# A change to a kernel

A Trainium2 kernel in raw Bass. Each change is traced through the code before it is run; then its result is given, and at the end why.

## The inputs

The reference program's inputs, by name, type and shape:

~~~text
x: float32 [4, 1024, 512]
cond_1024: float32 [4, 512]
mask_BxS_bf1: bool [4, 1024]
L0_cond_torus_dist: float32 [1, 1024, 1024]
L0_cond_ln1_g: float32 [512]
L0_cond_ln1_b: float32 [512]
L0_cond_Wqkv: float32 [512, 1536]
L0_cond_Wout: float32 [512, 512]
L0_cond_torus_scale: float32 [16]
L0_cond_ln2_g: float32 [512]
L0_cond_ln2_b: float32 [512]
L0_cond_W1: float32 [512, 2048]
L0_cond_b1: float32 [2048]
L0_cond_W2: float32 [2048, 512]
L0_cond_b2: float32 [512]
L0_cond_Wt: float32 [512, 1024]
L0_cond_bt: float32 [1024]
L1_cond_g1: float32 [512]
L1_cond_w_ada1: float32 [1024, 512]
L1_cond_b_ada1: float32 [1024]
L1_cond_w_qkv: float32 [1536, 512]
L1_cond_b_qkv: float32 [1536]
L1_cond_w_proj: float32 [512, 512]
L1_cond_b_proj: float32 [512]
L1_cond_g2: float32 [512]
L1_cond_w_ada2: float32 [1024, 512]
L1_cond_b_ada2: float32 [1024]
L1_cond_w_fc1: float32 [2048, 512]
L1_cond_b_fc1: float32 [2048]
L1_cond_w_fc2: float32 [512, 2048]
L1_cond_b_fc2: float32 [512]
~~~

## The kernel

This version passes the check below. Parts that the changes do not touch are left out, as marked.

~~~python
from contextlib import ExitStack
import concourse.bass as bass
from concourse import mybir
F32, F32R, BF16, F16, U8 = mybir.dt.float32, mybir.dt.float32r, mybir.dt.bfloat16, mybir.dt.float16, mybir.dt.uint8
ACT, ALU, AX = mybir.ActivationFunctionType, mybir.AluOpType, mybir.AxisListType
P = 128
B, L, D, H, F = 4, 1024, 512, 16, 2048
HD = D // H
T = B * L
DC, FC, LT = D // P, F // P, L // P
BLK = 512
NBLK, TPB = T // BLK, BLK // P
# ... lines 13 to 21 left out
    def up(self, by=1):
        self.n += by
        return self.h, by
class Engine:
    def __init__(self, e, own):
        self.e, self.own, self.seen = e, own, {}
    def wait_ge(self, sem, value):
        value += sem.base
        if value > self.seen.get(sem, 0):
            self.e.wait_ge(sem.h, value)
            self.seen[sem] = value
# ... lines 33 to 36 left out
        self.bufs, self.n, self.freed, self.at = bufs, 0, [()] * len(bufs), {}
# ... lines 38 to 43 left out
        self.at[key] = self.bufs[k]
# ... lines 45 to 47 left out
        self.bufs, self.sems, self.n, self.freed, self.at = bufs, sems, 0, [()] * len(bufs), {}
# ... lines 49 to 54 left out
        self.at[key] = self.bufs[k], self.sems[k], self.sems[k].n - self.sems[k].base + 16 * n_dma
# ... lines 56 to 64 left out
        k, before = i % len(self.bufs), i // len(self.bufs)
# ... lines 66 to 78 left out
        self.sp = Engine(nc.sync, self.new_sem())
# ... lines 80 to 84 left out
        self.K, self.nc, self.name, self.sems, self.n = K, K.nc, name, [], 0
# ... lines 86 to 110 left out
def load_table(nc, index):
    nc.scalar.add_instruction(mybir.InstLoadActFuncSet(name=nc.get_next_instruction_name(), engine=mybir.EngineType.Activation,
                                                       act_func_set_id=index, ins=[], outs=[]))
def stage_qkv0(K):
    nc, a, pe, dve, act, pool, sp = K.nc, K.a, K.pe, K.dve, K.act, K.pool, K.sp
    with Stage(K, "A") as S:
# ... lines 117 to 144 left out
        def sync_program():
# ... lines 146 to 154 left out
            for i in range(NBLK):
                if i + 2 < NBLK:
                    load_x(i + 2)
                for j in range(2 * DC):
# ... lines 159 to 161 left out
                    for n, part in enumerate(("hi", "lo")):
                        nc.sync.dma_start(K.qk_s[w, part][c * P:(c + 1) * P, i * BLK:(i + 1) * BLK],
# ... lines 164 to 215 left out
        def modulate(i):
# ... lines 217 to 219 left out
            for c in range(DC):
                act.wait_ge(s_turned, DC * i + c + 1)
                nc.scalar.activation(hT[:, c, :], ps_r.at["turned", i, c][:], ACT.Identity, bias=K.B0[:, c, b:b + 1],
# ... lines 223 to 255 left out
            dve.wait_ge(s_pow, i + 1)
            nc.vector.tensor_tensor(t_, r, r, ALU.mult).then_inc(*dve.own.up())
            dve.settle()
            nc.vector.tensor_tensor(t_, t_, v, ALU.mult).then_inc(*dve.own.up())
            dve.settle()
            nc.vector.tensor_scalar(t_, t_, -0.5, 1.5, ALU.mult, ALU.add).then_inc(*dve.own.up())
            dve.settle()
            nc.vector.tensor_tensor(r, r, t_, ALU.mult).then_inc(*dve.own.up())
            dve.settle()
            for t in range(TPB):
                op = nc.vector.tensor_scalar(x[:, t, :], x[:, t, :], mv[:, t, 0:1], wk[i % 2][:, 1, t:t + 1], ALU.subtract, ALU.mult)
            op.then_inc(*s_x.up())
        def low_half(i):
            dve.wait_ge(s_hi, i + 1)
            if i >= 2:
                dve.wait_ge(s_mm, (2 * DC + TPB) * (i - 1))
            nc.vector.tensor_tensor(lo[i % 2][:], hT[:], hi[i % 2][:], ALU.subtract).then_inc(*s_lo.up())
        def vector_program():
            dve.wait_ge(s_ident, 1)
            nc.vector.tensor_copy(K.identb[:], K.ident[:]).then_inc(*dve.own.up())
            stats(0)
            normalise(0)
            w_split_lo(0)
            dve.wait_ge(s_const, 16 * N_CONST)
            dve.wait_ge(s_cond, 1)
            nc.vector.tensor_tensor(tp[:], pt[:], btT[:].unsqueeze(2).to_broadcast([P, 2 * DC, B]), ALU.add).then_inc(*dve.own.up())
            dve.settle()
            nc.vector.tensor_scalar(tp[:, 0:DC, :], tp[:, 0:DC, :], 1.0, None, ALU.add).then_inc(*dve.own.up())
            dve.settle()
            nc.vector.tensor_tensor(K.G0[:], tp[:, 0:DC, :], l1g[:].unsqueeze(2).to_broadcast([P, DC, B]), ALU.mult)
            nc.vector.tensor_tensor(K.B0[:], tp[:, 0:DC, :], l1b[:].unsqueeze(2).to_broadcast([P, DC, B]), ALU.mult).then_inc(*dve.own.up())
            dve.settle()
            nc.vector.tensor_tensor(K.B0[:], K.B0[:], tp[:, DC:, :], ALU.add).then_inc(*s_mod.up())
            nc.vector.tensor_scalar(K.cpad[:], mkr8[:], -NEG, NEG, ALU.mult, ALU.add).then_inc(*dve.own.up())
            low_half(0)
            w_split_lo(1)
            w_split_lo(2)
            for i in range(NBLK):
                for j in range(2 * DC):
                    sg = qst.bufs[(2 * DC * i + j) % len(qst.bufs)]
                    dve.wait_ge(s_qhi, 2 * DC * i + j + 1)
                    nc.vector.scalar_tensor_tensor(sg[:, 1, :], ps_r.at["mm", i, j][:], -INV_SQRT_HD if j < DC else 1.0, sg[:, 0, :],
                                                   ALU.mult, ALU.subtract).then_inc(*s_qlo.up())
                    if i + 1 < NBLK and j == 1:
                        stats(i + 1)
                    if i + 1 < NBLK and j == 3:
                        normalise(i + 1)
                if i + 1 < NBLK:
                    low_half(i + 1)
        def gpsimd_program():
            nc.gpsimd.memset(K.ident[:], 0.0).then_inc(*pool.own.up())
            nc.gpsimd.memset(K.ones[:], 1.0)
            nc.gpsimd.memset(K.mhalf[:], -0.5)
            nc.gpsimd.memset(K.round[:], ROUND).then_inc(*pool.own.up())
            pool.settle()
            nc.gpsimd.affine_select(out=K.ident[:], in_=K.ident[:], compare_op=ALU.not_equal, fill=1.0, base=0,
                                    pattern=[[-1, P]], channel_multiplier=1).then_inc(*s_ident.up())
            for i in range(NBLK):
                pool.wait_ge(s_var, i + 1)
                nc.gpsimd.tensor_tensor(wk[i % 2][:, 1, :], wk[i % 2][:, 0, :], K.mhalf[:], ALU.pow).then_inc(*s_pow.up())
                pool.wait_ge(s_hT, DC * (i + 1))
                if i >= 2:
                    pool.wait_ge(s_mm, (2 * DC + TPB) * (i - 1))
                nc.gpsimd.tensor_scalar(hi[i % 2][:], hT[:], 1.0, 1.0, ALU.mult, ALU.mult).then_inc(*s_hi.up())
        sync_program()
        tensor_program()
        scalar_program()
        vector_program()
        gpsimd_program()
PAIR, GRP = 2, 4
QW = L // 4
HALF = LT // 2
N_HEADS = B * H
N_PAIRS = N_HEADS // PAIR
N_TILES = N_HEADS * LT
def stage_attention(K, lay):
    nc, a, pe, dve, act, pool, sp = K.nc, K.a, K.pe, K.dve, K.act, K.pool, K.sp
    bias = lay == 0
    rows_s = 3 * HD + (1 if bias else 0)
    V_LAG = 4 + LT
# ... lines 336 to 342 stand in the diff
        pT = [S.sb(f"PT{n_}{i}", [P, LT, L]) for i in range(2)]
        mn = [S.sb(f"mn{n_}{i}", [P, LT]) for i in range(3)]
        sums = [S.sb(f"sm{n_}{i}", [P, LT]) for i in range(5)]
        ov = [S.sb(f"ov{n_}{i}", [P, QW]) for i in range(2)]
        og = S.stores("og" + n_, 2, [P, LT, GRP * HD])
        sp_r = S.ps_ring(f"sp{n_}", 2, [P, L])
        pt_r = S.ps_ring(f"pt{n_}", 3, [P, HALF, P])
        po = S.ps(f"po{n_}", [P, QW])
        s_score, s_min, s_exp, s_turn, s_pv, s_ov, s_ovT, s_rec, s_out = (S.sem() for _ in range(9))
        s_cp_act, s_cp_dve = S.sem(), S.sem()
        if bias:
            dist = S.sb("dist", [P, LT, L])
            s_dist = [S.sem() for _ in range(LT)]
            bt = [S.sb(f"biastile{i}", [P, L]) for i in range(2)]
            s_bias, s_one = S.sem(), S.sem()
        n_act = [0]
        for s in range(N_TILES):
            for g in range(2):
                n_act.append(n_act[-1] + by_act[(2 * s + g) % len(by_act)])
        def copied(s, g):
            u = 2 * s + g
            return (s_cp_act, n_act[u + 1]) if by_act[u % len(by_act)] else (s_cp_dve, u + 1 - n_act[u + 1])
        def load_pair(p):
            b, h = p // (H // PAIR), p % (H // PAIR) * PAIR
# ... lines 367 to 381 stand in the diff
            b, h = divmod(g * GRP, H)
            buf, s = og.of(g)
# ... lines 384 to 391 stand in the diff
                    nc.sync.dma_start(dist[:, t, :], a["dist"][t * P:(t + 1) * P, :]).then_inc(*s_dist[t].up(16))
            load_pair(1)
            stored = 0
            for p in range(2, N_PAIRS):
                if p >= 2 * stored + 6:
                    store_group(stored)
                    stored += 1
                load_pair(p)
            for g in range(stored, N_HEADS // GRP):
                store_group(g)
            og.done(sp)
        def score(s):
# ... lines 404 to 409 stand in the diff
                                      ks[0:rows_s, j, g * BLK:(g + 1) * BLK], start=True, stop=True)
            op.then_inc(*s_score.up())
        def turn_output(n):
            ps = pt_r.take(pe, ("out", n), (s_out, n + 1))
            pe.wait_ge(s_ov, n + 1)
            for i in range(QW // P):
                op = nc.tensor.transpose(ps[:, i, :], ov[n % 2][:, i * P:(i + 1) * P], K.ident[:])
            op.then_inc(*s_ovT.up())
        def times_v(s):
            n, kb = divmod(s, LT)
            p, j = divmod(n, PAIR)
            v = v_l.ready(pe, p)
            for t in range(LT - 2, LT):
                for g in range(2):
                    pe.wait_ge(*copied(n * LT + t, g))
            if kb == 0:
                pe.wait_ge(s_ov, n)
            for g in range(4):
                op = nc.tensor.matmul(po[g * HD:(g + 1) * HD, :], v[:, kb, j * HD:(j + 1) * HD],
                                      pT[n % 2][:, kb, g * QW:(g + 1) * QW], start=kb == 0, stop=kb == LT - 1)
            if kb == LT - 1:
                op.then_inc(*s_pv.up())
        def turn(s):
            sn = sn_b[s % 5]
            pe.wait_ge(s_exp, s + 1)
            for g in range(2):
                ps = pt_r.take(pe, ("turn", s, g), copied(s, g))
                for i in range(HALF):
                    op = nc.tensor.transpose(ps[:, i, :], sn[:, (g * HALF + i) * P:(g * HALF + i + 1) * P], K.ident[:])
                op.then_inc(*s_turn.up())
        def tensor_program():
            for s in range(0, N_TILES + V_LAG + 4, 2):
                if s < N_TILES:
                    score(s)
                    score(s + 1)
                n, t = divmod(s - V_LAG - LT - 2, LT)
                if 0 <= s - 4 < N_TILES:
                    turn(s - 4)
                if n >= 0 and t == 0:
                    turn_output(n)
                if 0 <= s - V_LAG < N_TILES:
                    times_v(s - V_LAG)
                    times_v(s - V_LAG + 1)
                if 0 <= s - 4 < N_TILES:
                    turn(s - 3)
        def copy_turned(s, g, engine):
            n, t = divmod(s, LT)
            if by_act[(2 * s + g) % len(by_act)] != (engine is act):
                return
            if n >= 2:
                engine.wait_ge(s_pv, n - 1)
            engine.wait_ge(s_turn, 2 * s + g + 1)
            dst, src = pT[n % 2][:, g * HALF:(g + 1) * HALF, t * P:(t + 1) * P], pt_r.at["turn", s, g][:]
            if engine is act:
                nc.scalar.activation(dst, src, ACT.Copy).then_inc(*s_cp_act.up())
            else:
                nc.vector.tensor_copy(dst, src).then_inc(*s_cp_dve.up())
        def exponential(s):
            n, t = divmod(s, LT)
            if t == 0 and n >= 5:
                act.wait_ge(s_out, n - 4)
            act.wait_ge(s_min, s + 1)
            sn = sn_b[s % 5]
# ... lines 473 to 478 stand in the diff
                    if 0 <= s - 2 < N_TILES:
                        exponential(s - 2 + i)
                    if n >= 0 and t == 0 and i == 0:
                        act.wait_ge(s_pv, n + 1)
                        if n >= 2:
                            act.wait_ge(s_ovT, n - 1)
                        nc.scalar.activation(ov[n % 2][:], po[:], ACT.Copy).then_inc(*s_ov.up())
                    if 0 <= s - 4 < N_TILES:
                        for g in range(2):
                            copy_turned(s - 4 + i, g, act)
        def minimum(s):
            n, t = divmod(s, LT)
            sn = sn_b[s % 5]
            if s >= 5:
                dve.wait_ge(s_turn, 2 * (s - 4))
            if t == 0 and n >= 3:
                dve.wait_ge(s_exp, (n - 2) * LT)
            dve.wait_ge(s_score, s + 1)
            m = mn[n % 3][:, t:t + 1]
            if bias:
                dve.wait_ge(s_bias, s + 1)
                nc.vector.tensor_tensor_reduce(sn[:], sp_r.at[s][:], bt[s % 2][:], 1.0, 3.4e38, ALU.add, ALU.min, m).then_inc(*s_min.up())
            else:
                nc.vector.tensor_scalar(sn[:], sp_r.at[s][:], 1.0, None, ALU.mult, ALU.min, m).then_inc(*s_min.up())
        def output(n):
            b, h = divmod(n, H)
            buf = og.room(dve, n // GRP)
            two = QW // P
            sm, ps = sums[n % 5], pt_r.at["out", n]
            dve.wait_ge(s_rec, n + 1)
            dve.wait_ge(s_ovT, n + 1)
            hc = slice(h % GRP * HD, (h % GRP + 1) * HD)
            for i in range(two):
                op = nc.vector.tensor_tensor(buf[:].rearrange("p (g i) d -> p i g d", i=two)[:, i, :, hc],
                                             ps[:, i, :].rearrange("p (g d) -> p g d", d=HD),
                                             sm[:].rearrange("p (g i) -> p i g", i=two)[:, i, :].unsqueeze(2).to_broadcast([P, LT // two, HD]),
                                             ALU.mult)
            op.then_inc(*s_out.up())
        def vector_program():
            for s in range(0, N_TILES + V_LAG + 4, 2):
                n, t = divmod(s - V_LAG - LT, LT)
                for i in range(2):
                    if s < N_TILES:
                        minimum(s + i)
                    if n >= 0 and t == 0 and i == 0:
                        dve.wait_ge(s_exp, (n + 1) * LT)
                        nc.vector.reciprocal(sums[n % 5][:], sums[n % 5][:]).then_inc(*s_rec.up())
                    if 0 <= s - 4 < N_TILES:
                        for g in range(2):
                            copy_turned(s - 4 + i, g, dve)
                n, t = divmod(s - V_LAG - LT - 2, LT)
                if n >= 0 and t == 0:
                    output(n)
        def gpsimd_program():
            if not bias:
                return
            for i in range(3):
                op = nc.gpsimd.memset(qs_l.bufs[i][96:97, :, :].bitcast(F32), 1.0)
            op.then_inc(*s_one.up())
            for s in range(N_TILES):
                n, t = divmod(s, LT)
                pool.wait_ge(s_dist[t], 16)
                if s >= 2:
                    pool.wait_ge(s_min, s - 1)
                nc.gpsimd.tensor_scalar(bt[s % 2][:], dist[:, t, :], K.ascale[:, n % H:n % H + 1], 1.0, ALU.mult, ALU.mult).then_inc(*s_bias.up())
        sync_program()
        tensor_program()
        vector_program()
        scalar_program()
        gpsimd_program()
def stage_attention1(K):
    nc, a, pe, dve, act, pool, sp = K.nc, K.a, K.pe, K.dve, K.act, K.pool, K.sp
    ROWS = 3 * HD
    NW, TAIL = N_TILES // 4, 7
    with Stage(K, "T1") as S:
        load_table(nc, 6)
        qs_l, ks_l = S.loads("QS1", 3, [P, PAIR, L], F32R), S.loads("KS1", 3, [P, PAIR, L], F32R)
        v_l = S.loads("Vp1", 4, [P, LT, PAIR * HD])
        pT = [S.sb(f"PT1{i}", [P, LT, L]) for i in range(2)]
        two = [S.sb(f"two1{i}", [P, L]) for i in range(6)]
        mn, mm = [S.sb(f"mn1{i}", [P, LT]) for i in range(2)], [S.sb(f"mm1{i}", [P, 2, LT], F32R) for i in range(2)]
        mr = [S.sb(f"mr1{i}", [2 * LT, P]) for i in range(2)]
        ov = [S.sb(f"ov1{i}", [P, 2 * QW]) for i in range(2)]
        rec = [S.sb(f"rec1{i}", [P, 2, 4]) for i in range(2)]
        og = S.stores("og1", 2, [P, LT, GRP * HD])
        ps_r = S.ps_ring("s1", 2, [P, L])
        pst_r = S.ps_ring("st1", 3, [P, BLK])
        po = S.ps("po1", [P, 2 * QW])
        s_neg, s_score, s_min, s_mm, s_mt, s_mr, s_st, s_exp, s_two, s_pv, s_sum = (S.sem() for _ in range(11))
        s_row = [S.sem() for _ in range(2)]
        s_ov, s_turn, s_rec, s_out = (S.sem() for _ in range(4))
        def load_pair(p):
            b, h = p // (H // PAIR), p % (H // PAIR) * PAIR
            def part(w, half):
                return K.qk_s[w, half][h * HD:(h + PAIR) * HD, b * L:(b + 1) * L].rearrange("(j p) t -> p j t", p=HD)
            last = 2 * (p + 1) * PAIR * LT
            qs, s_q = qs_l.take(sp, p, 3, (s_st, last))
            ks, s_k = ks_l.take(sp, p, 3, (s_st, last))
            for n, (qp, kp) in enumerate((("hi", "hi"), ("hi", "lo"), ("lo", "hi"))):
                rows = slice(n * HD, (n + 1) * HD)
                nc.sync.dma_start(qs[rows, :, :].bitcast(F32), part("q", qp)).then_inc(*s_q.up(16))
                nc.sync.dma_start(ks[rows, :, :].bitcast(F32), part("k", kp)).then_inc(*s_k.up(16))
            v, s_v = v_l.take(sp, p, 1, (s_pv, (p + 1) * PAIR * LT))
            nc.sync.dma_start(v[:], K.v_s[b * L:(b + 1) * L, h * HD:(h + PAIR) * HD].rearrange("(t p) d -> p t d", p=P)).then_inc(*s_v.up(16))
        def store_group(g):
            b, h = divmod(g * GRP, H)
            buf, s = og.of(g)
            sp.wait_ge(s_out, (g + 1) * GRP)
            nc.sync.dma_start(K.o_s[b * L:(b + 1) * L, h * HD:(h + GRP) * HD].rearrange("(t p) d -> p t d", p=P), buf[:]).then_inc(*s.up(16))
        def rows_to_queries(n):
            p, j = divmod(n, PAIR)
            sp.wait_ge(s_mr, n + 1)
            for half in range(2):
                nc.sync.dma_start(qs_l.at[p][0][ROWS + half:ROWS + half + 1, j, :].bitcast(F32).rearrange("o (t p) -> o t p", p=P),
                                  mr[n % 2][half * LT:(half + 1) * LT, :]).then_inc(*s_row[n % 2].up(16))
        def sync_program():
            load_pair(0)
            load_pair(1)
            load_pair(2)
            for n in range(N_HEADS):
                rows_to_queries(n)
                g, k = divmod(n - 7, GRP)
                if k == 0 and g >= 0:
                    store_group(g)
                p, k = divmod(n + 4, PAIR)
                if k == 0 and 3 <= p < N_PAIRS:
                    load_pair(p)
            for g in range(N_HEADS // GRP - 1, N_HEADS // GRP):
                store_group(g)
            og.done(sp)
        def score(u):
            n, t = divmod(u, LT)
            p, j = divmod(n, PAIR)
            qs, ks = qs_l.ready(pe, p), ks_l.ready(pe, p)
            ps = ps_r.take(pe, u, (s_min, u + 1))
            for g in range(L // BLK):
                op = nc.tensor.matmul(ps[:, g * BLK:(g + 1) * BLK], qs[0:ROWS, j, t * P:(t + 1) * P],
                                      ks[0:ROWS, j, g * BLK:(g + 1) * BLK], start=True, stop=True)
            op.then_inc(*s_score.up())
        def score_turned(u, g):
            n, kb = divmod(u, LT)
            p, j = divmod(n, PAIR)
# ... lines 621 to 771 left out
SHAPE = {"qkv": (D, 3 * D), "proj": (D, D), "fc1": (D, F), "fc2": (F, D), "ada1": (D, 2 * D), "ada2": (D, 2 * D)}
TERN_ORDER = ((4, "ada1"), (5, "ada2"), (0, "qkv"), (1, "proj"), (2, "fc1"), (3, "fc2"))
CH = 2 * D
def pieces(n):
    rows, cols = SHAPE[n]
    wide = CH if cols % CH == 0 else D
    tall = CH // wide
    return [(slice(c * P, (c + tall) * P), slice(n0, n0 + wide), wide)
            for c in range(0, rows // P, tall) for n0 in range(0, cols, wide)]
def stage_mlp0(K):
    nc, a, pe, dve, act, pool, sp = K.nc, K.a, K.pe, K.dve, K.act, K.pool, K.sp
# ... lines 783 to 800 left out
def stage_outproj(K, load_w, hf, s_hf):
    nc, a, pe, dve, act, pool, sp = K.nc, K.a, K.pe, K.dve, K.act, K.pool, K.sp
    with Stage(K, "C") as S:
# ... lines 804 to 898 left out
        def affine(i):
# ... lines 900 to 902 left out
            for c in range(DC):
                op = nc.scalar.activation(buf[:, c, :], px_r.at[i][:, c * P:(c + 1) * P], ACT.Identity,
                                          bias=b2[:, c:c + 1], scale=g2[:, c:c + 1])
# ... lines 906 to 969 left out
def stage_fc0(K, load_w, w1_l, w2_l, s_w1l, s_w2l, hf, s_hf):
    nc, a, pe, dve, act, pool, sp = K.nc, K.a, K.pe, K.dve, K.act, K.pool, K.sp
    LAG = 2
    with Stage(K, "M") as S:
# ... lines 974 to 1007 left out
        at = {}
# ... lines 1009 to 1017 left out
        def sync_work(kind, i, n, c, piece):
# ... lines 1019 to 1029 left out
            rows, cols, wide = piece
            buf, s = raw.take(sp, (kind, n, c), 1, (s_raw, at[kind, n, c] + 1))
            nc.sync.dma_start(buf[:].rearrange("p (c n) -> p c n", n=wide), a[SRC[n]][rows, cols].rearrange("(c p) n -> p c n", p=P)).then_inc(*s.up(16))
# ... lines 1033 to 1035 left out
        def sync_store(kind, i, n, c, piece):
            if kind != "tern" or n.startswith("ada"):
                return
            rows, cols, wide = piece
# ... lines 1040 to 1042 left out
            nc.sync.dma_start(K.tern_s[n][rows, cols].rearrange("(c p) n -> p c n", p=P),
                              buf[:].rearrange("p (c n) -> p c n", n=wide)).then_inc(*s.up(16))
        def sync_program():
# ... lines 1046 to 1051 left out
            for u in range(N_STEP):
# ... lines 1053 to 1070 left out
                if f == 8:
                    for t in range(TPB):
                        rows = rows_of(i, t)
                        x, s = x_l.take(sp, (i, t), 1, (s_xst[t], 16 * (i + 1)), (s_xb, TPB * i + t + 1))
                        nc.sync.dma_start(x[:], K.x1_s[rows, :]).then_inc(*s.up(16))
# ... lines 1076 to 1189 left out
        def scalar_program():
# ... lines 1191 to 1195 left out
            for u in range(N_STEP):
# ... lines 1197 to 1204 left out
                nc.scalar.activation(gf[u % 2][:], pf_r.at[u][:], ACT.Gelu_apprx_tanh, bias=b1T[:, f:f + 1]).then_inc(*s_gf.up())
# ... lines 1206 to 1209 left out
        def vector_work(kind, i, n, c, piece):
# ... lines 1211 to 1220 left out
            elif kind == "mean":
                rows, cols = SHAPE[n]
# ... lines 1223 to 1226 left out
                nc.vector.tensor_scalar(w, w, 1.0 / (rows * cols), Q_EPS, ALU.mult, ALU.max).then_inc(*dve.own.up())
# ... lines 1228 to 1320 left out
def bias_rows(K, S, name, n, s_raw, s_split, s_row):
    nc, dve, sp = K.nc, K.dve, K.sp
    rows, rest = S.sb("brow" + name, [P, n], BF16), S.sb("brest" + name, [6, n])
# ... lines 1324 to 1326 left out
    def split():
        nc.vector.memset(rows[:], 0.0).then_inc(*dve.own.up())
        dve.settle()
        dve.wait_ge(s_raw, 16)
        nc.vector.tensor_copy(rows[0:6, :], rest[:]).then_inc(*dve.own.up())
        dve.settle()
        nc.vector.tensor_tensor(rest[:], rest[:], rows[0:6, :], ALU.subtract).then_inc(*dve.own.up())
# ... lines 1334 to 1337 left out
    def place():
        sp.wait_ge(s_split, 1)
        for row, (_, piece) in enumerate(PIECES):
            if piece:
                nc.sync.dma_start(rows[row:row + 1, :], (None, second, third)[piece][row:row + 1, :]).then_inc(*s_row.up(16))
    return rows, load, split, place
# ... lines 1344 to 1355 left out
    nc, sp = K.nc, K.sp
# ... lines 1357 to 1366 left out
def stage_qkv1(K):
    nc, a, pe, dve, act, pool, sp = K.nc, K.a, K.pe, K.dve, K.act, K.pool, K.sp
    with Stage(K, "D") as S:
# ... lines 1370 to 1396 left out
        def sync_program():
# ... lines 1398 to 1405 left out
            for s in range(NT + TAIL):
# ... lines 1407 to 1409 left out
                if 0 <= i < NT:
# ... lines 1411 to 1413 left out
                    if i % TPB == TPB - 1:
                        cols = slice(i // TPB * BLK, (i // TPB + 1) * BLK)
                        for w in "qk":
                            buf, sem = st[w].of(i // TPB)
                            sp.wait_ge(s_lo[w], i + 1)
                            for n, part in enumerate(("hi", "lo")):
                                nc.sync.dma_start(K.qk_s[w, part][:, cols].rearrange("(c p) t -> p c t", p=P),
# ... lines 1421 to 1466 left out
        def round_x(i):
# ... lines 1468 to 1470 left out
            nc.scalar.activation(jx[i % 2][:], xn[i % 4][:], ACT.Identity, scale=col(i, 8), bias=K.round[:]).then_inc(*s_jx.up())
# ... lines 1472 to 1589 left out
def stage_mlp1(K):
    nc, a, pe, dve, act, pool, sp = K.nc, K.a, K.pe, K.dve, K.act, K.pool, K.sp
    with Stage(K, "F") as S:
# ... lines 1593 to 1620 left out
        def load_tile(i):
            rows = slice(i * P, (i + 1) * P)
            o, s = o_l.take(sp, i, 1, (s_oq, i + 1))
            nc.sync.dma_start(o[:], K.o_s[rows, :]).then_inc(*s.up(16))
            x, s = x_l.take(sp, i, 1, (s_x3, i + 1))
            nc.sync.dma_start(x[:], K.x2b_s[rows, :]).then_inc(*s.up(16))
# ... lines 1627 to 1715 left out
        def round_o(i):
# ... lines 1717 to 1720 left out
            nc.scalar.activation(oq[i % 2][:], o_l.at[i][0][:], ACT.Identity, scale=col(i, 1), bias=off[:, 0:1]).then_inc(*s_oq.up())
        def copy_oT(i):
# ... lines 1723 to 1725 left out
            nc.scalar.activation(oT[i % 2][:], po[:, 0:D].bitcast(F16).rearrange("p (c q) -> p c q", q=P), ACT.Identity,
                                 bias=off[:, 1:2]).then_inc(*s_oT.up())
# ... lines 1728 to 1731 left out
        def round_x(i):
# ... lines 1733 to 1735 left out
            nc.scalar.activation(xq[i % 2][:], xn[i % 3][:], ACT.Identity, scale=col(i, 8), bias=off[:, 0:1]).then_inc(*s_xq.up())
        def copy_xT(i):
# ... lines 1738 to 1740 left out
            nc.scalar.activation(xT[i % 2][:, 0:DC, :], px[:, 0:D].bitcast(F16).rearrange("p (c q) -> p c q", q=P), ACT.Identity,
                                 bias=off[:, 1:2]).then_inc(*s_xT.up())
# ... lines 1743 to 1748 left out
        def round_h(i):
            act.wait_ge(s_sh, i + 1)
            act.wait_ge(s_gb, i + 1)
            nc.scalar.activation(h[i % 3][:], h[i % 3][:], ACT.Identity, scale=col(i, 13), bias=K.round[:]).then_inc(*s_jh.up())
# ... lines 1753 to 1911 left out
def build_program(nc, a, out):
    top = ExitStack()
    with top:
        K = Kernel(nc, top, a, out)
        def scratch(name, shape, dt=F32):
            return nc.dram_tensor(name, shape, dt, kind="Internal").ap()
        K.qk_s = {(w, p): scratch(f"s_{w}{p}", (D, T)) for w in "qk" for p in ("hi", "lo")}
        K.v_s, K.o_s = scratch("s_v", (T, D)), scratch("s_o", (T, D))
        K.x1_s, K.x2_s, K.x2b_s = (scratch("s_" + n, (T, D)) for n in ("x1", "x2", "x2b"))
        K.h2_s = scratch("s_h2", (D, T))
        K.tern_s = {n: scratch("s_t" + n, SHAPE[n], BF16) for n in ("qkv", "proj", "fc1", "fc2")}
        K.emb_s = {i: scratch(f"s_emb{i}", (B, 2, D)) for i in (1, 2)}
        sb = lambda name, shape, dt=F32: top.enter_context(nc.sbuf_tensor(name, shape, dt))
        K.ident, K.identb, K.ones = sb("ident", [P, P]), sb("identb", [P, P], BF16), sb("ones", [P, P])
        K.G0, K.B0, K.ascale = sb("G0", [P, DC, B]), sb("B0", [P, DC, B]), sb("ascale", [P, H])
        K.cpad, K.mhalf = sb("cpad", [B, L], F32R), sb("mhalf", [P, TPB])
        K.round, K.wmean = sb("round", [P, 1]), sb("wmean", [P, 6])
# ... lines 1929 to 1956 left out
~~~

## The check

Each version is built for the chip and then run in the instruction-level simulator with its race detector on. The run must end, and the outputs must be finite and agree with the reference within bounds. A version can fail by a data race, a semaphore race, a deadlock, NaN or inf, wrong values, a read of memory that it has not written, or a refusal by the build. The simulator fills memory that was never written with NaN and refuses most reads of bytes that still belong to an earlier tile.

## Change 1, to the kernel above

~~~diff
--- before.py
+++ after.py
@@ -336,7 +336,6 @@
     by_act = (True, False, True, False) * 3 + (True, False, True, True)
     with Stage(K, f"T{lay}") as S:
         n_ = f"{lay}"
-        load_table(nc, 6)
         qs_l, ks_l = S.loads("QS" + n_, 3, [P, PAIR, L], F32R), S.loads("KS" + n_, 3, [P, PAIR, L], F32R)
         v_l = S.loads("Vp" + n_, 4, [P, LT, PAIR * HD])
         sn_b = [S.sb(f"Sn{n_}{i}", [P, L]) for i in range(5)]
@@ -367,15 +366,16 @@
             def part(w, half):
                 return K.qk_s[w, half][h * HD:(h + PAIR) * HD, b * L:(b + 1) * L].rearrange("(j p) t -> p j t", p=HD)
             last_tile = (p + 1) * PAIR * LT
+            k_queue = nc.scalar if p == 0 else nc.sync
             qs, s_q = qs_l.take(sp, p, 3, (s_score, last_tile))
             ks, s_k = ks_l.take(sp, p, 3 + (PAIR if bias else 0), (s_score, last_tile))
             for n, (qp, kp) in enumerate((("hi", "hi"), ("hi", "lo"), ("lo", "hi"))):
                 rows = slice(n * HD, (n + 1) * HD)
                 nc.sync.dma_start(qs[rows, :, :].bitcast(F32), part("q", qp)).then_inc(*s_q.up(16))
-                nc.sync.dma_start(ks[rows, :, :].bitcast(F32), part("k", kp)).then_inc(*s_k.up(16))
+                k_queue.dma_start(ks[rows, :, :].bitcast(F32), part("k", kp)).then_inc(*s_k.up(16))
             if bias:
                 for j in range(PAIR):
-                    nc.sync.dma_start(ks[96:97, j, :].bitcast(F32), K.cpad[b:b + 1, :].bitcast(F32)).then_inc(*s_k.up(16))
+                    k_queue.dma_start(ks[96:97, j, :].bitcast(F32), K.cpad[b:b + 1, :].bitcast(F32)).then_inc(*s_k.up(16))
             v, s_v = v_l.take(sp, p, 1, (s_pv, (p + 1) * PAIR))
             nc.sync.dma_start(v[:], K.v_s[b * L:(b + 1) * L, h * HD:(h + PAIR) * HD].rearrange("(t p) d -> p t d", p=P)).then_inc(*s_v.up(16))
         def store_group(g):
@@ -384,8 +384,6 @@
             sp.wait_ge(s_out, (g + 1) * GRP)
             nc.sync.dma_start(K.o_s[b * L:(b + 1) * L, h * HD:(h + GRP) * HD].rearrange("(t p) d -> p t d", p=P), buf[:]).then_inc(*s.up(16))
         def sync_program():
-            if bias:
-                sp.wait_ge(s_one, 1)
             load_pair(0)
             if bias:
                 for t in range(LT):
@@ -404,6 +402,8 @@
             n, t = divmod(s, LT)
             p, j = divmod(n, PAIR)
             qs, ks = qs_l.ready(pe, p), ks_l.ready(pe, p)
+            if bias:
+                pe.wait_ge(s_one, 1)
             ps = sp_r.take(pe, s, (s_min, s + 1))
             for g in range(L // BLK):
                 op = nc.tensor.matmul(ps[:, g * BLK:(g + 1) * BLK], qs[0:rows_s, j, t * P:(t + 1) * P],
@@ -473,6 +473,7 @@
             nc.scalar.activation(sn[:], sn[:], ACT.Exp, scale=-1.0, bias=mn[n % 3][:, t:t + 1],
                                  accum_out=sums[n % 5][:, t:t + 1]).then_inc(*s_exp.up())
         def scalar_program():
+            load_table(nc, 6)
             for s in range(0, N_TILES + V_LAG + 4, 2):
                 n, t = divmod(s - V_LAG - LT, LT)
                 for i in range(2):
~~~

### Trace

1. Hunks in order.
- `load_table(nc, 6)` leaves the head of the stage (ScalarE stream).
- `k_queue` is `nc.scalar` for p = 0, else `nc.sync`. It issues the three `ks` DMAs and the two `ks[96:97]` DMAs on `s_k`.
- `sp.wait_ge(s_one, 1)` leaves `sync_program`.
- `pe.wait_ge(s_one, 1)` enters `score`.
- `load_table(nc, 6)` enters the head of `scalar_program`.

2. Table load. The calls run sync, tensor, vector, scalar, gpsimd. The ScalarE stream becomes: five DMAs of pair 0 (three without bias), the table load, then the loop. The first `exponential(0)` comes at s = 2, i = 0, so set 6 is loaded before the first `ACT.Exp`, on the same in-order queue. No activation stands between the old place and the new one.

3. Legality of the moved DMAs. The Trainium skill, DMA: Bandwidth & Descriptors, states that a DMA issued from ACT is HWDGE like one from SP, and that casts and accumulates need GpSimd. Both sides are F32: `ks[...].bitcast(F32)` from `K.qk_s`, and `K.cpad[...].bitcast(F32)`. There is no cast, and only two engines issue HWDGE DMAs.

4. Waits the moved DMAs lose. `ks_l.take(sp, p, ...)` makes SP wait until the slot is free. Is a ScalarE DMA then unguarded? For p = 0 the slot is 0, first use, and `freed` starts as `[()] * len(bufs)`, so there is no wait to lose. Pairs 1 and 2 take slots 1 and 2 on SP. Pair 3 reuses slot 0 on SP after `s_score` ≥ 16, the end of pair 0, whose matmuls waited for all five ScalarE DMAs. Pair 31 takes slot 1, also on SP. The reuse chain holds.

5. Stage entry. The moved DMAs read `K.qk_s` (stored by the earlier stage's `nc.sync.dma_start`) and `K.cpad` (written by VectorE with `dve.own.up()`). They write SBUF that an earlier stage may have used. The body of `Stage`, lines 86 to 110, is left out, so its barrier cannot be read. The printed code shows that other engines already need it: GpSimd's `memset(qs_l.bufs[i][96:97...])` is its first instruction and has no wait, and in the old code SP waited only on `s_one` before reading `K.qk_s`. No printed wait on SP ordered these reads in a way that ScalarE now lacks.

6. Count on `s_k`. The target is `n - base + 16 * n_dma`, which gives 80 for p = 0 with bias and 48 without. All increments for pair 0 come from ScalarE's queue, and the total is unchanged. PE waits for the full sum, which needs every DMA landed. The next increments on that semaphore (pair 3, from SP, target 160) follow `s_score` ≥ 16, which follows PE's wait for 80. No early increment can fill the count.

7. The removed wait on `s_one`. Does the memset now overlap an SP DMA? GpSimd writes partition 96 of the three `qs` buffers. The `qs` DMAs write `rows` 0:32, 32:64 and 64:96, with HD = 512 / 16 = 32. The partitions are disjoint, so no write meets another write. Row 96 of `ks` is in a different tensor. The `v` and `dist` loads touch neither. The old wait served only to order PE's read of row 96 through `s_q`.

8. The new wait. With bias, `rows_s` = 97, and the matmul reads `qs[0:97, ...]`. `score(0)` waits on `s_one` ≥ 1 before its first matmul. Later calls emit nothing, since `value > self.seen.get(sem, 0)` fails. `s_one` has one increment, on the third memset only. Is slot 0's memset covered? The Trainium skill, GPSIMD Engine Reference, warns that consecutive Pool instructions are no barrier across cores, but core k serves partitions 16k to 16k+15 and starts the next instruction after finishing its share. All three memsets write partition 96, which is core 6, so the third follows the first two on one core. With lay ≠ 0 the wait is skipped and `s_one` is never named.

9. Deadlock. GpSimd's memsets wait on nothing. ScalarE's DMAs stand first in its stream with no wait, so `ks_l.ready(pe, 0)` can be met. SP has one wait fewer. `exponential(0)` waits on `s_min` ≥ 1, which needs `s_score` ≥ 1 and `s_bias` ≥ 1, both reachable through `s_dist[0]` and the pair 0 loads. No cycle forms.

10. Weighing. No printed line yields a fault, and no space changes. The riskiest new access is PE's read of `qs` row 96, closed by `pe.wait_ge(s_one, 1)`. Next are ScalarE's first DMAs at stage entry, which rest on the unprinted stage barrier. The version is expected to pass.

Verdict before the run: it passes the check (chance of passing: 85 in 100).

### Result

The version failed with a data race.

~~~text
RaceCondition: Serialization hazard (Pool instruction with Q7 core 0 writing SBUF partitions 96-111 then Pool instruction with Q7 core 6 writing SBUF partitions 96-111): the earlier instruction is Pool instruction #29 and engine Pool is only synchronized with Pool instructions through #26 when the current instruction issues; two Q7 cores both reading, or both writing, the same 16 SBUF partitions at the same time can corrupt data and hang the Pool engine (seen on trn2 hardware). Make the Pool engine wait for the earlier instruction's completion before it issues the current one.
Earlier instruction:
I-17913 :  PL Memset out=[dt.float32@QS02_set+196608:[[2048, 1], [1, 2048]]] mode=Const constant=1065353216  update:S[s38]++1
Current instruction:
I-17915 :  PL TensorScalarPtr wait:S[s29]>=24 out=[dt.float32@biastile0_set:[[1024, 128], [1, 1024]]] in=[dt.float32@dist_set:[[8192, 128], [1, 1024]], dt.float32@ascale_set:[[16, 128], [1, 1]], 1] op0=AluOpType.mult reverse0=False op1=AluOpType.mult reverse1=False apply_transpose=False is_tensor_scalar_addr=False is_scalar_tensor_tensor=False is_tensor_tensor_scan=False negate_second_output=False  update:S[s37]++1
~~~

## Trying a fix

Two Pool writes to partitions 96-111 are unordered. The earlier, I-17913, is the last `memset` of `qs_l.bufs[i][96:97, :, :]` (`QS02`), which updates `S[s38]`, that is `s_one`. Pool cores are counted from the operand's start partition, so row 96 falls to core 0. The later, I-17915, is the first `tensor_scalar` into `bt[0]` (`biastile0`, 128 partitions), where core 6 writes 96-111. Pool is synchronized only through #26, while the memset is #29. Step 8 put the memsets on core 6 and missed this. Formerly SP waited for `s_one` before it issued the `dist` loads, so Pool's wait on `s_dist[0]` also followed the memsets. Deleting `sp.wait_ge(s_one, 1)` cut that path. Pool needs its own wait for `s_one` before the loop. Restoring SP's wait would delay the loads again, and PE's new wait does not order Pool.

~~~diff
--- before.py
+++ after.py
@@ -537,4 +537,5 @@
                 op = nc.gpsimd.memset(qs_l.bufs[i][96:97, :, :].bitcast(F32), 1.0)
             op.then_inc(*s_one.up())
+            pool.wait_ge(s_one, 1)
             for s in range(N_TILES):
                 n, t = divmod(s, LT)
~~~

The third memset signals `s_one` and the earlier two use the same core 0, so the wait puts all three before every `bt` write. Its count is the one PE already uses, and the only increment comes before the wait in Pool's stream, so no cycle forms. No space is added. The remaining risk is a second fault hidden by the first, such as ScalarE's first loads at stage entry, which rest on unprinted lines. A pass is the likelier result. Chance of passing: 90 in 100.

The patched version passed the check.

The run confirms that one wait on Pool suffices under the check; the patched version was not run on a chip. It cures the fault and keeps every line of the change. Only Pool's freedom to start the first `bt` write before the memsets complete is given up. "PE's new wait does not order Pool" is too broad: from s = 2, `pool.wait_ge(s_min, s - 1)` follows PE's wait, so only s = 0 and 1 lacked the order.

## Why change 1 failed

The message gives the deciding rule: two Q7 cores must not both write, or both read, the same 16 partitions at once. The two writes reported here are to different tensors. The Trainium skill, GPSIMD Engine Reference, agrees that consecutive Pool instructions are no barrier between cores. Before the change, SP's wait carried the order through the `dist` loads. The message says that such an overlap can corrupt data and hang the Pool engine, as seen on trn2 hardware.

The trace in hindsight. Step 7 went wrong: "The old wait served only to order PE's read of row 96 through `s_q`." It looked at the `dist` loads that SP issues after the wait only for overlapping bytes, not for the ordering that they carry to GpSimd's `tensor_scalar`. For s = 0 and 1 no other wait stands between the memsets and the writes to `bt`. No step visited that pair of neighbouring Pool instructions, and step 9 used `s_dist[0]` only for deadlock.

Step 8 cited the warning about Q7 cores but applied it only among the three memsets. Its "partition 96, which is core 6" is false, since the cores are counted from the operand's start partition. Its conclusion that one core runs all three memsets holds, because each covers the same single partition.

Step 10's "No printed line yields a fault" is therefore false. The counts in steps 4 and 6 (16, 80, 48, slot 1) recount correctly.

To carry over. When a wait is moved off the head of a DMA queue, list every semaphore that the queue's later DMAs increment and every ordering carried through them. Check in particular GpSimd instructions whose operands start at different partitions. Where two different Q7 cores both write, or both read, the same block of 16 partitions, or one reads what the other wrote, GpSimd needs an order that follows the earlier instruction's completion before it issues the later one. That order may come from its own wait or through another engine or a DMA.
